# A change to a kernel

A Trainium2 kernel in raw Bass. Each change is traced through the code before it is run; then its result is given, and at the end why.

## The inputs

From the reference program:

~~~python
kernel_name = 'mk_prb_d1_jaxref_r8_6e9a6e'
~~~

The reference program's inputs, by name, type and shape:

~~~text
L0_attn_x: float32 [16, 256, 256]
L0_attn_wq: float32 [256, 256]
L0_attn_wk: float32 [256, 256]
L0_attn_wv: float32 [256, 256]
L0_attn_wo: float32 [256, 256]
L0_attn_fq1_w: float32 [16, 16]
L0_attn_fq1_b: float32 [16]
L0_attn_fq2_w: float32 [16, 16]
L0_attn_fq2_b: float32 [16]
L0_attn_fk1_w: float32 [16, 16]
L0_attn_fk1_b: float32 [16]
L0_attn_fk2_w: float32 [16, 16]
L0_attn_fk2_b: float32 [16]
L0_attn_norm_w: float32 [16]
L0_ffn_router_w: float32 [8, 256]
L0_ffn_gate_w: float32 [8, 512, 256]
L0_ffn_up_w: float32 [8, 512, 256]
L0_ffn_down_w: float32 [8, 256, 512]
~~~

## The kernel

This version passes the check below. Parts that the changes do not touch are left out, as marked.

~~~python
from contextlib import ExitStack
import concourse.bass as bass
from concourse import mybir
from concourse.alu_op_type import AluOpType as ALU
F32 = mybir.dt.float32
F32R = mybir.dt.float32r
BF16 = mybir.dt.bfloat16
I32 = mybir.dt.int32
U32 = mybir.dt.uint32
ACT = mybir.ActivationFunctionType
X_AXIS = mybir.AxisListType.X
P = 128
NT = 4096
D = 256
KC = D // P
BLK = 512
NBLK = NT // BLK
TT = BLK // P
DK = 16
HH = P // DK
PAIRS = HH // 2
NE = 8
NI = 512
IC = NI // P
TOP_P = 0.9
LN_EPS = 1e-5
RMS_EPS = 1e-5
AUG = D + NE
# ... lines 29 to 34 stand in the diff
NGROUP = 2 * 2 * PAIRS
NS = 2
LAG = 2
DMA = 16
def group(i):
    return i // (2 * PAIRS), i // PAIRS % 2, i % PAIRS
class Chain:
    def __init__(self, eng, sem, base=None):
        self.eng, self.sem, self.base, self.n = eng, sem, base, 0
    def link(self, ins):
        ins.then_inc(self.sem, 1)
        self.n += 1
        self.eng.wait_ge(self.sem, self.n if self.base is None else self.base + self.n)
class TileCounts:
    def __init__(self, eng, n_tiles):
        self.eng, self.n_tiles = eng, n_tiles
        self.present = eng.alloc_register("tiles_of_expert")
        self.following = eng.alloc_register("tiles_of_next")
# ... lines 53 to 62 stand in the diff
    ctx = ExitStack()
    with ctx:
        def sb(name, shape, dt=F32):
            return ctx.enter_context(nc.sbuf_tensor(name, shape, dt))
        def ps(name, shape, dt=F32):
            return ctx.enter_context(nc.psum_tensor(name, shape, dt))
        def sem(name):
# ... lines 70 to 72 left out
        table = nc.dram_tensor("gather_table", [NT, AUG], F32, kind="Internal").ap()
# ... lines 74 to 78 left out
        before = sb("before", [P, P], BF16)
        ones_bf = sb("ones_bf", [P, P], BF16)
        lo_iota = sb("lo_iota", [P, P])
        hi_iota = sb("hi_iota", [P, NT // P])
# ... lines 83 to 89 left out
        wqk_hi = sb("wqk_hi", [P, 4, KC, D], F32R)
        wqk_lo = sb("wqk_lo", [P, 4, KC, D], F32R)
        wvr_hi = sb("wvr_hi", [P, KC, AUG], F32R)
        wvr_lo = sb("wvr_lo", [P, KC, AUG], F32R)
        wo_hi = sb("wo_hi", [P, KC, D], F32R)
        wo_lo = sb("wo_lo", [P, KC, D], F32R)
        feat = sb("feat", [P, 4, P])
        w_raw = sb("w_raw", [P, WE])
        w_hi = [sb(f"w_hi{i}", [P, WE], F32R) for i in range(2)]
        w_lo = [sb(f"w_lo{i}", [P, WE], F32R) for i in range(2)]
# ... lines 100 to 102 left out
        idx_acc = sb("idx_acc", [P, NE, 2, NT // P])
        idx_all = sb("idx_all", [P, NE * (NT // P)], U32)
        n_tiles = sb("n_tiles", [1, NE + 1], I32)
# ... lines 106 to 108 left out
        xa = sb1("xa", [P, TT, D])
# ... lines 110 to 118 left out
        xna = sb1("xna", [P, TT, AUG])
# ... lines 120 to 132 left out
        on = sb1("on", [P, 2, BLK])
        on_hi = sb1("on_hi", [P, 2, BLK], F32R)
        on_lo = sb1("on_lo", [P, 2, BLK], F32R)
        xr = sb1("xr", [P, TT, D])
        yout = sb1("yout", [P, TT, D])
# ... lines 138 to 152 left out
        oh_hi = sb1("oh_hi", [P, TT * NE, NT // P])
        oh_rhs = sb1("oh_rhs", [P, TT * NE, 2, NT // P], BF16)
# ... lines 155 to 158 left out
        idx_f = sb2("idx_f", [P, NE, NT // P])
        cnt_i = sb2("cnt_i", [1, NE], I32)
        xg = sb2("xg", [P, SUB, AUG])
        g_idx = sb2("g_idx", [P, SUB], U32)
        s_idx = sb2("s_idx", [P, SUB], U32)
        gT_hi = sb2("gT_hi", [P, KC, FT], F32R)
        gT_lo = sb2("gT_lo", [P, KC, FT], F32R)
        sg = sb2("sg", [P, IC, FT])
        h = sb2("h", [P, IC, FT])
        h_hi = sb2("h_hi", [P, IC, FT], F32R)
        h_lo = sb2("h_lo", [P, IC, FT], F32R)
        ybuf = sb2("ybuf", [P, SUB, D])
        w_tok = sb2("w_tok", [P, (NE * MAX_TILES + 1) * SUB * NE])
        A = [ps(f"A{i}", [P, 512]) for i in range(4)]
        S = [ps(f"S{i}", [P, 512]) for i in range(2)]
# ... lines 174 to 179 left out
        ms_bank = A[1]
        xt_banks = [A[2], A[0]]
        scores_banks = S
        O = [ps(f"O{i}", [P, 512]) for i in range(2)]
        names = ("small_in vo_in natural masks counts feat_ok fused_ps fused_ok split_ok setup_dve setup_act "
                 "x_in xn_ok xt_ps xhi_ok xlo_ok lg_ok proj_ps t2_ok qk_ok v_ps v_ok kf_ok kt_ps kt_ok kv_ps kv_ok "
                 "s_ps s_ok pv_ps sq_ok ms_ps ro_ok var_ok rs0_ok ln_x_ok ln_o_ok on_ok onhi_ok onlo_ok wo_ps xr_in yout_free y_ok "
# ... lines 187 to 193 stand in the diff
         s_ps, s_ok, pv_ps, sq_ok, ms_ps, ro_ok, var_ok, rs0_ok, ln_x_ok, ln_o_ok, on_ok, onhi_ok, onlo_ok, wo_ps, xr_in, yout_free, y_ok,
# ... lines 195 to 201 stand in the diff
        down0 = 2 * KC * NI
        def bank_gu(ic):
            return (A[1], A[2], A[3], S[0])[ic]
        block = ctx.enter_context(nc.Block())
        @block.sync
        def _(sp):
            sp.dma_start(xa[:, :, :], x_blk[0]).then_inc(x_in, DMA)
            sp.dma_start(smalls[:, :], small).then_inc(small_in, DMA)
            sp.dma_start(nat, wqk_nat).then_inc(natural, DMA)
            sp.dma_start(wvr_raw, wvr).then_inc(vo_in, DMA)
            sp.dma_start(wo_raw, wo).then_inc(vo_in, DMA)
            sp.wait_ge(split_ok, 2)
            sp.dma_start(w_raw[:, :], wffn[0]).then_inc(w_in, DMA)
            sp.wait_ge(xn_ok, 1)
            sp.dma_start(xa[:, :, :], x_blk[1]).then_inc(x_in, DMA)
            def first_half(s, first, more):
                if not first:
                    sp.wait_ge(y_ok, 2 * s)
                    sp.dma_start(xr[:, :, :], x_blk[s - 1]).then_inc(xr_in, DMA)
                sp.wait_ge(w_ok, s + 1)
                sp.dma_start(table_blk[s], xna[:, :, :]).then_inc(table_in, DMA)
                if not first:
                    sp.wait_ge(y_ok, 2 * s + 2)
                    sp.dma_start(out_blk[s - 1], yout[:, :, :]).then_inc(yout_free, DMA)
                if more:
                    sp.wait_ge(xn_ok, s + 2)
# ... lines 228 to 234 stand in the diff
            first_half(NBLK - 2, False, False)
            first_half(NBLK - 1, False, False)
            sp.wait_ge(y_ok, 2 * NBLK)
            sp.dma_start(xr[:, :, :], x_blk[NBLK - 1]).then_inc(xr_in, DMA)
# ... lines 239 to 245 stand in the diff
            g = nc.gpsimd
            g.memset(ident[:, :], 0.0).then_inc(pool_step, 1)
            g.memset(head_mask[:, :, :], 1.0).then_inc(pool_step, 1)
            g.memset(causal[:, :], 1.0).then_inc(pool_step, 1)
            g.memset(before[:, :], 1.0).then_inc(pool_step, 1)
            g.memset(lower_e[:, :, :], 1.0).then_inc(pool_step, 1)
            pool.wait_ge(pool_step, 5)
# ... lines 253 to 266 left out
            g.tensor_scalar(head_mean[:, :], head_mask[:, :, :].rearrange("p h d -> p (h d)"), 1.0 / DK, None,
                            ALU.mult).then_inc(masks, 1)
# ... lines 269 to 271 left out
            g.iota(hi_iota[:, :], pattern=[[P, NT // P]], base=0, channel_multiplier=0,
                   allow_small_or_imprecise_dtypes=True)
            g.iota(part[:, :], pattern=[[0, 1]], base=0, channel_multiplier=1, allow_small_or_imprecise_dtypes=True)
            g.iota(from_end[:, :], pattern=[[-P, TT]], base=NT - 1, channel_multiplier=-1,
# ... lines 276 to 281 left out
            g.memset(yout[:, 0, 0:1], 0.0).then_inc(yout_free, DMA)
            def first_keys(s, half):
# ... lines 284 to 286 left out
                g.tensor_tensor(kf[:, half, :, :], first[0], first[1], ALU.add).then_inc(kf_ok, 1)
            def outputs_low(s, half):
                pool.wait_ge(onhi_ok, 2 * s + half + 1)
                g.tensor_tensor(on_lo[:, half, :], on[:, half, :], on_hi[:, half, :].bitcast(F32),
                                ALU.subtract).then_inc(onlo_ok, 1)
            def low_piece(par, c0):
                whi = w_hi[par][:, bass.ds(c0, PW)]
# ... lines 294 to 303 stand in the diff
                    pool.wait_ge(yout_free, 2 * DMA)
                    g.iota(s_idx[:, :], pattern=[[P, SUB]], base=0, channel_multiplier=1).then_inc(pool_step, 1)
# ... lines 306 to 312 stand in the diff
                    outputs_low(s - 1, 1)
                first_keys(s, 1)
                if last:
                    for piece in range(PIECES):
                        pool.wait_ge(whi_ok, piece + 1)
                        low_piece(0, piece * PW)
# ... lines 319 to 325 left out
            with pool.Fori(0, NBLK - 2) as s:
# ... lines 327 to 334 left out
            step = pool.alloc_register("pool_steps")
            pool.reg_mov(step, 13)
            def link(ins):
                ins.then_inc(pool_step, 1)
                pool.wait_ge(pool_step, pool.snap(step) + 1)
                pool.reg_add(step, step, 1)
                pool.sem_inc(pool_gate, 1)
            pool.wait_ge(tab_ok, 1)
            pool.wait_ge(table_in, DMA * NBLK)
# ... lines 344 to 351 stand in the diff
                n = pool.snap(done)
                pool.wait_ge(xg_free, n + 1)
                pool.wait_ge(wt_ok, n + 1)
                pool.sem_inc(pool_gate, 1)
                link(g.tensor_copy(g_idx[:, :], idx_all[:, bass.ds(col, SUB)]))
                for sub in range(SUB):
                    pool.indirect_dma_start(
# ... lines 359 to 415 stand in the diff
            a.preload_act_table_set("natural_log_exp_and_others")
            def token_rstd(s):
                act.wait_ge(var_ok, s + 1)
                a.activation(ln_x[:, :], var_eps[:, :], ACT.Ln).then_inc(ln_x_ok, 1)
                act.wait_ge(ln_x_ok, s + 1)
                a.activation(rstd_x[:, :], ln_x[:, :], ACT.Exp, scale=-0.5).then_inc(rs0_ok, 1)
            def head_rstd(s, half):
# ... lines 423 to 425 left out
                a.activation(rstd_o[:, half, :], ln_o[:, half, :], ACT.Exp, scale=-0.5).then_inc(ro_ok, 1)
            def heads_hi(s, half):
                act.wait_ge(on_ok, 2 * s + half + 1)
                a.activation(on_hi[:, half, :], on[:, half, :], ACT.Copy).then_inc(onhi_ok, 1)
            def front(s, banks=xt_banks):
                for c in range(KC):
                    act.wait_ge(xt_ps, KC * s + c + 1)
                    a.activation(xT_hi[:, c, :], banks[c][:, :], ACT.Copy).then_inc(xhi_ok, 1)
            def one_hot_tokens(s):
                act.wait_ge(slot_ok, s + 1)
                a.activation(oh_rhs[:, :, 0, :], oh_hi[:, :, :], ACT.Copy, scale=part[:, 0:1])
                for t in range(TT):
                    e = slice(t * NE, (t + 1) * NE)
                    last = a.activation(oh_rhs[:, e, 1, :], oh_hi[:, e, :], ACT.Copy, scale=tile_no[:, t:t + 1])
                last.then_inc(oh_ok, 1)
            def keys2(s, half):
                act.wait_ge(proj_ps, 4 * s + (1, 4)[half])
                for par in range(2):
                    a.activation(t2k[:, half, par, :], k_banks[half][1][:, :], ACT.Identity, bias=parity_b[:, par:par + 1],
                                 scale=parity[:, par:par + 1]).then_inc(t2_ok, 1)
            def queries2(s, half):
                act.wait_ge(proj_ps, 4 * s + half + 2)
                a.activation(t2q[:, half, :], q_banks[half][1][:, :], ACT.Identity, bias=bq2[:, 0:1],
                             scale=DK ** -0.5).then_inc(t2_ok, 1)
            def high_piece(par, c0):
                a.activation(w_hi[par][:, bass.ds(c0, PW)], w_raw[:, bass.ds(c0, PW)], ACT.Copy).then_inc(whi_ok, 1)
            def values_out(s, t):
                act.wait_ge(v_ps, TT * s + (1, 3, 2, 4)[t])
                a.activation(vz[:, t, :, 0:4:3, :], values_banks[t][:, 0:D].rearrange("p (g e d) -> p g e d", e=2, d=DK),
                             ACT.Copy).then_inc(v_ok, 1)
            def keys_by_token(s, half):
                act.wait_ge(kt_ps, 2 * s + half + 1)
                a.activation(k_tok[:, half, :, :].rearrange("p b m -> p (b m)"), kt_banks[half][:, 0:2 * P],
                             ACT.Copy).then_inc(kt_ok, 1)
            def squares(s, half):
                act.wait_ge(pv_ps, NGROUP * s + NGROUP // 2 * (half + 1))
                a.activation(sq[:, half, :], O[half][:, :], ACT.Square).then_inc(sq_ok, 1)
            def first_half(s, first, last):
# ... lines 464 to 481 left out
                if last:
                    act.wait_ge(w_in, DMA)
                    for piece in range(PIECES):
                        high_piece(0, piece * PW)
# ... lines 486 to 496 left out
            for f in range(4):
# ... lines 498 to 500 left out
                a.activation(wqk_hi[:, f, :, :].rearrange("p c n -> p (c n)"), A[f][:, :], ACT.Copy).then_inc(setup_act, 1)
# ... lines 502 to 506 left out
            with act.Fori(0, NBLK - 2) as s:
                second_half(s, False)
                first_half(s + 1, False, False)
            second_half(NBLK - 2, False)
            first_half(NBLK - 1, False, True)
            second_half(NBLK - 1, True)
            squares(NBLK - 1, 1)
            head_rstd(NBLK - 1, 1)
            heads_hi(NBLK - 1, 1)
            one_hot_tokens(NBLK - 1)
# ... lines 517 to 569 stand in the diff
            chain_reg = dve.alloc_register("dve_base")
            dve.reg_mov(chain_reg, 0)
            def norm_stats(s, chain):
                dve.wait_ge(x_in, DMA * s + DMA)
                for t in range(TT):
                    last = v.bn_stats(stats[:, t, :], xa[:, t, :])
                chain.link(last)
                dve.sem_inc(dve_gate, 1)
                for t in range(TT):
                    last = v.bn_aggr(mv[:, t, :], stats[:, t, :])
                chain.link(last)
                v.tensor_scalar(var_eps[:, :], mv[:, :, 1], LN_EPS, None, ALU.add).then_inc(var_ok, 1)
            def norm_refine(s, chain):
                dve.wait_ge(rs0_ok, s + 1)
                chain.link(v.tensor_tensor(newton[:, :], rstd_x[:, :], rstd_x[:, :], ALU.mult))
                chain.link(v.tensor_tensor(newton[:, :], newton[:, :], var_eps[:, :], ALU.mult))
                chain.link(v.tensor_scalar(newton[:, :], newton[:, :], -0.5, 1.5, ALU.mult, ALU.add))
                chain.link(v.tensor_tensor(rstd_x[:, :], rstd_x[:, :], newton[:, :], ALU.mult))
            def norm_apply(s, first=False):
                if not first:
                    dve.wait_ge(table_in, DMA * s)
                    dve.wait_ge(xt_ps, KC * s)
                for t in range(TT):
                    last = v.tensor_scalar(xna[:, t, 0:D], xa[:, t, :], mv[:, t, 0:1], rstd_x[:, t:t + 1],
                                           ALU.subtract, ALU.mult)
                last.then_inc(xn_ok, 1)
            def tokens_low(s, c, banks=xt_banks):
                dve.wait_ge(xhi_ok, KC * s + c + 1)
                v.tensor_tensor(xT_lo[:, c, :], banks[c][:, :], xT_hi[:, c, :].bitcast(F32), ALU.subtract).then_inc(xlo_ok, 1)
            def logits_out(s, half):
                dve.wait_ge(v_ok, TT * s + 2 * half + 2)
                v.tensor_copy(lg[:, half, :], values_banks[half][:, D:AUG])
                v.tensor_copy(lg[:, half + 2, :], values_banks[half + 2][:, D:AUG]).then_inc(lg_ok, 1)
            def queries(s, half):
                dve.wait_ge(t2_ok, 6 * s + half + 3)
                v.scalar_tensor_tensor(q[:, half, :], q_banks[half][0][:, :], smalls[:, 4 * DK:4 * DK + 1], t2q[:, half, :],
                                       ALU.add, ALU.mult).then_inc(qk_ok, 1)
            def keys(s, half):
                for par in range(2):
                    dve.wait_ge(t2_ok, 6 * s + (1, 5)[half] + par)
                    v.scalar_tensor_tensor(kz[:, half, par, :], k_banks[half][0][:, :], smalls[:, 4 * DK + 2:4 * DK + 3],
                                           t2k[:, half, par, :], ALU.add, ALU.mult).then_inc(qk_ok, 1)
            def masked_scores(s, i):
                dve.wait_ge(s_ps, NGROUP * s + i + 1)
                v.tensor_tensor(s_sb[:, i % NS, :, :], scores_banks[i % NS][:, :].rearrange("p (n c) -> p n c", n=4),
                                causal[:, :].unsqueeze(1).to_broadcast([P, 4, P]), ALU.mult).then_inc(s_ok, 1)
            def softmax_head(s, chain):
                dve.wait_ge(lg_ok, 2 * s + 2)
                chain.link(v.tensor_reduce(mx[:, :], lg[:, :, :], axis=X_AXIS, op=ALU.max))
                v.tensor_tensor(ls[:, :, :], lg[:, :, :], mx[:, :].unsqueeze(2).to_broadcast([P, TT, NE]),
                                ALU.subtract).then_inc(ls_ok, 1)
            def softmax_tail(s, chain):
                dve.wait_ge(ex_ok, s + 1)
                chain.link(v.tensor_reduce(sm[:, :], ex[:, :, :], axis=X_AXIS, op=ALU.add))
                chain.link(v.reciprocal(sm[:, :], sm[:, :]))
                chain.link(v.tensor_tensor(pr[:, :, :], ex[:, :, :], sm[:, :].unsqueeze(2).to_broadcast([P, TT, NE]),
                                           ALU.mult))
            def choose(s, step, chain):
                pf = pr[:, :, :].unsqueeze(2).to_broadcast([P, TT, NE, NE])
                pe = pr[:, :, :].unsqueeze(3).to_broadcast([P, TT, NE, NE])
                if step == 0:
                    v.tensor_tensor(c_gt[:, :, :, :], pf, pe, ALU.is_gt)
                    chain.link(v.tensor_tensor(c_eq[:, :, :, :], pf, pe, ALU.is_equal))
                if step == 1:
                    chain.link(v.tensor_tensor(c_eq[:, :, :, :], c_eq[:, :, :, :],
                                               lower_e[:, :, :].unsqueeze(1).to_broadcast([P, TT, NE, NE]), ALU.mult))
                    chain.link(v.tensor_tensor(c_gt[:, :, :, :], c_gt[:, :, :, :], c_eq[:, :, :, :], ALU.add))
                if step == 2:
                    chain.link(v.tensor_tensor(c_gt[:, :, :, :], c_gt[:, :, :, :], pf, ALU.mult))
                    chain.link(v.tensor_reduce(cum[:, :, :], c_gt[:, :, :, :], axis=X_AXIS, op=ALU.add))
                    chain.link(v.tensor_scalar(keep[:, :, :], cum[:, :, :], TOP_P, None, ALU.is_le))
                    v.tensor_copy(sel[:, :, :], keep[:, :, :]).then_inc(sel_ok, 1)
                    v.tensor_tensor(xna[:, :, D:AUG], pr[:, :, :], keep[:, :, :], ALU.mult).then_inc(w_ok, 1)
            def slots(s, step, chain):
                if step == 0:
                    dve.wait_ge(rank_ps, s + 1)
                    for t in range(TT):
                        chain.link(v.tensor_tensor(base[:, t + 1, :], base[:, t, :],
                                                   rank_bank[:, TT * NE + t * NE:TT * NE + (t + 1) * NE], ALU.add))
                    v.tensor_tensor(slot[:, :, :], rank_bank[:, 0:TT * NE].rearrange("p (t e) -> p t e", t=TT),
                                    base[:, 0:TT, :], ALU.add).then_inc(rank_ok, 1)
                    return
                chain.link(v.tensor_scalar(keep[:, :, :], keep[:, :, :], -1.0, 1.0, ALU.mult, ALU.add))
                chain.link(v.tensor_tensor(keep[:, :, :], keep[:, :, :],
                                           from_end[:, :].unsqueeze(2).to_broadcast([P, TT, NE]), ALU.mult))
                dve.wait_ge(rank_ok, s + 1)
                chain.link(v.tensor_tensor(slot[:, :, :], slot[:, :, :], keep[:, :, :], ALU.add))
                chain.link(v.tensor_copy(slot_i[:, :, :], slot[:, :, :]))
                chain.link(v.tensor_scalar(lo_i[:, :, :], slot_i[:, :, :], P - 1, None, ALU.bitwise_and))
                chain.link(v.tensor_copy(slot_lo[:, :, :], lo_i[:, :, :]))
                chain.link(v.tensor_tensor(slot_hi[:, :, :], slot[:, :, :], slot_lo[:, :, :], ALU.subtract))
                n = TT * NE
                hi = slot_hi[:, :, :].rearrange("p t e -> p (t e)")
                v.tensor_tensor(oh_hi[:, :, :], hi_iota[:, :].unsqueeze(1).to_broadcast([P, n, NT // P]),
                                hi.unsqueeze(2).to_broadcast([P, n, NT // P]), ALU.is_equal).then_inc(slot_ok, 1)
                v.tensor_scalar(from_end[:, :], from_end[:, :], float(-BLK), None, ALU.add)
                chain.link(v.tensor_copy(base[:, 0, :], base[:, TT, :]))
            def one_hot(s, t):
                ins = v.tensor_tensor(oh_lo[:, t * NE:(t + 1) * NE, :], lo_iota[:, :].unsqueeze(1).to_broadcast([P, NE, P]),
# ... lines 669 to 671 left out
            def head_norm(s, half, chain):
                dve.wait_ge(ro_ok, 2 * s + half + 1)
                v.tensor_tensor(on[:, half, :], O[half][:, :], rstd_o[:, half, :], ALU.mult).then_inc(on_ok, 1)
            def state(s, half):
                dve.wait_ge(kv_ps, 2 * s + half + 1)
                v.tensor_tensor(kv[:, half, :, :], kt_banks[half][:, 2 * P:4 * P].rearrange("p (n m) -> p n m", n=2),
                                head_mask[:, :, :].rearrange("p h d -> p (h d)").unsqueeze(1).to_broadcast([P, 2, P]),
                                ALU.mult).then_inc(kv_ok, 1)
            def add_residual(s, i):
                if i == 0:
                    dve.wait_ge(xr_in, DMA * s + DMA)
                    dve.wait_ge(yout_free, DMA * s + DMA)
                dve.wait_ge(wo_ps, 2 * s + i + 1)
                v.tensor_tensor(yout[:, 2 * i:2 * i + 2, :], wo_banks[i][:, :].rearrange("p (t d) -> p t d", t=2),
                                xr[:, 2 * i:2 * i + 2, :], ALU.add).then_inc(y_ok, 1)
            def add_indices(s):
                dve.wait_ge(idx_ps, s + 1)
                v.tensor_tensor(idx_acc[:, :, :, :].rearrange("p e a n -> p (e a n)"),
                                idx_bank[:, :], idx_acc[:, :, :, :].rearrange("p e a n -> p (e a n)"),
                                ALU.add).then_inc(idx_ok, 1)
                v.tensor_scalar(tile_no[:, :], tile_no[:, :], float(TT), None, ALU.add)
# ... lines 693 to 756 left out
            dve.wait_ge(small_in, DMA)
            dve.wait_ge(masks, 1)
            for f in range(4):
                v.tensor_tensor(feat[:, f, :].rearrange("p (h d) -> p h d", h=HH), head_mask[:, :, :],
                                smalls[:, f * DK:(f + 1) * DK].unsqueeze(1).to_broadcast([P, HH, DK]),
                                ALU.mult).then_inc(feat_ok, 1)
            norm_refine(0, chain)
            norm_apply(0, True)
            for par in range(2):
                last = v.tensor_reduce(parity[:, par:par + 1], head_mask[:, par:HH:2, 0:1].rearrange("p h d -> p d h"),
                                       axis=X_AXIS, op=ALU.add)
            chain.link(last)
            v.tensor_scalar(parity_b[:, :], parity[:, :], smalls[:, 4 * DK + 3:4 * DK + 4], None, ALU.mult)
            v.tensor_scalar(bq2[:, :], smalls[:, 4 * DK + 1:4 * DK + 2], DK ** -0.5, None,
                            ALU.mult).then_inc(setup_dve, 1)
            for c in range(KC):
                tokens_low(0, c, S)
            for f in range(4):
                dve.wait_ge(setup_act, f + 1)
                v.tensor_tensor(wqk_lo[:, f, :, :].rearrange("p c n -> p (c n)"), A[f][:, :],
                                wqk_hi[:, f, :, :].rearrange("p c n -> p (c n)").bitcast(F32),
                                ALU.subtract).then_inc(fused_ok, 1)
            dve.wait_ge(vo_in, 2 * DMA)
            for c in range(KC):
                last = v.tensor_scalar(wo_raw[:, c, :], wo_raw[:, c, :], smalls[:, 4 * DK + 4:4 * DK + 5], None,
                                       ALU.mult)
            chain.link(last)
            v.tensor_copy(wvr_hi[:, :, :], wvr_raw)
            chain.link(v.tensor_copy(wo_hi[:, :, :], wo_raw))
            v.tensor_tensor(wvr_lo[:, :, :], wvr_raw, wvr_hi[:, :, :].bitcast(F32), ALU.subtract)
            v.tensor_tensor(wo_lo[:, :, :], wo_raw, wo_hi[:, :, :].bitcast(F32), ALU.subtract).then_inc(split_ok, 1)
# ... lines 788 to 793 left out
            dve.reg_mov(chain_reg, chain.n)
            with dve.Fori(0, NBLK - 2) as s:
                chain = Chain(dve, dve_step, dve.snap(chain_reg))
                second_half(s, False, chain)
                first_half(s + 1, False, False, chain)
                dve.reg_add(chain_reg, chain_reg, chain.n)
            chain = Chain(dve, dve_step, dve.snap(chain_reg))
# ... lines 801 to 804 left out
            one_hot(NBLK - 1, 3)
            add_indices(NBLK - 1)
            dve.wait_ge(idx_ok, NBLK + 1)
            dve.wait_ge(table_in, DMA * NBLK)
            chain.link(v.scalar_tensor_tensor(idx_f[:, :, :], idx_acc[:, :, 1, :], float(P), idx_acc[:, :, 0, :],
                                              ALU.mult, ALU.add))
            v.tensor_copy(idx_all[:, :], idx_f[:, :, :].rearrange("p e n -> p (e n)"))
# ... lines 812 to 856 stand in the diff
            def product(out_ap, l_hi, l_lo, r_hi, r_lo, n, k):
                mm(out_ap, l_hi, r_hi, start=(k == 0), stop=False)
                mm(out_ap, l_hi, r_lo, start=False, stop=False)
                return mm(out_ap, l_lo, r_hi, start=False, stop=(k == n - 1))
            def transposes(s, c, banks=xt_banks):
                pe.wait_ge(xn_ok, s + 1)
# ... lines 863 to 870 left out
            def values_logits(s, t):
                tok = slice(t * P, (t + 1) * P)
                for c in range(KC):
                    o = product(values_banks[t][:, 0:AUG], xT_hi[:, c, tok], xT_lo[:, c, tok],
# ... lines 875 to 887 left out
            def values(s, i, first=False):
# ... lines 889 to 895 left out
                if chunk == 1 and g == 0:
                    pe.wait_ge(kv_ok, 2 * s + half + 1)
                    for b in range(2):
                        second = slice((2 * b + 1) * P, (2 * b + 2) * P)
                        mm(O[half][:, second], kv[:, half, b, :], q[:, half, second], start=False, stop=True,
                           skip_group_check=True)
                pe.wait_ge(s_ok, NGROUP * s + i + 1)
                for n in range(4):
                    t, par = n // 2 * 2 + chunk, n % 2
                    w = vz[:, t, half * PAIRS + g, 2 * par:2 * par + 2, :].rearrange("p a d -> p (a d)")
                    last = mm(O[half][32 * g:32 * g + 32, t * P:(t + 1) * P], w, s_sb[:, i % NS, n, :],
# ... lines 907 to 920 left out
            def output_projection(s, i):
                pe.wait_ge(onlo_ok, 2 * s + 2)
                for t in (2 * i, 2 * i + 1):
                    tok = slice(t * P, (t + 1) * P)
                    for half in range(2):
                        o = product(wo_banks[i][:, t % 2 * D:(t % 2 + 1) * D], on_hi[:, half, tok], on_lo[:, half, tok],
# ... lines 927 to 1014 left out
            pe.wait_ge(natural, DMA)
            for f in range(4):
                pe.wait_ge(feat_ok, f + 1)
                for kc in range(KC):
                    for hc in range(2):
                        last = mm(A[f][:, kc * D + hc * P:kc * D + hc * P + P], nat[:, f // 2, hc, kc * P:(kc + 1) * P],
# ... lines 1021 to 1026 left out
            pe.nop().then_inc(split_ok, 1)
# ... lines 1028 to 1033 left out
            with pe.Fori(0, NBLK - 2) as s:
# ... lines 1035 to 1037 left out
            first_half(NBLK - 1, False)
            second_half(NBLK - 1, True)
            pe.wait_ge(ln_o_ok, 2 * NBLK - 1)
            mean_squares(NBLK - 1, 1)
            output_projection(NBLK - 1, 0)
            pe.wait_ge(idx_ok, NBLK)
            slot_tokens(NBLK - 1)
# ... lines 1045 to 1050 stand in the diff
            def tokens(n):
                pe.wait_ge(gathered, n * (SUB * DMA) + SUB * DMA)
                for c in range(KC):
                    for sub in range(SUB):
                        last = nc.tensor.transpose(A[0][:, c * FT + sub * P:c * FT + (sub + 1) * P],
                                                   xg[:, sub, c * P:(c + 1) * P], ident[:, :])
                last.then_inc(xg_free, 1)
            tokens(0)
            pe.wait_ge(y_ok, 2 * NBLK + 2)
            tiles = TileCounts(pe, n_tiles)
            with pe.Fori(0, NE // 2) as ep:
                for par in range(2):
                    n = tiles.now()
                    tiles.load_next(ep * 2 + (par + 1))
                    pe.wait_ge(wsplit, ep * (2 * PIECES) + PIECES * (par + 1))
                    pe.sem_inc(pe_gate, 1)
                    with pe.Fori(0, n):
                        t = pe.snap(done)
                        pe.wait_ge(glo_ok, t + 1)
                        for ic in range(IC):
                            pe.wait_ge(h_free, t * IC + (ic + 1))
                            for m in range(2):
                                for c in range(KC):
                                    w = slice(m * KC * NI + c * NI + ic * P, m * KC * NI + c * NI + (ic + 1) * P)
                                    last = product(bank_gu(ic)[:, m * FT:(m + 1) * FT], w_hi[par][:, w], w_lo[par][:, w],
# ... lines 1076 to 1083 stand in the diff
                            for sub in range(SUB):
                                tok = slice(sub * P, (sub + 1) * P)
                                last = product(O[sub][:, 0:D], h_hi[:, ic, tok], h_lo[:, ic, tok],
                                               w_hi[par][:, w], w_lo[par][:, w], IC, ic)
                                if ic == IC - 1:
                                    last.then_inc(y_ps, 1)
                        pe.reg_add(done, done, 1)
                    tiles.step()
def kernel(**inputs):
# ... lines 1093 to 1098 left out
    arrays = {
        "x": a["x"].reshape(NT, D),
# ... lines 1101 to 1105 left out
        "wffn": np.concatenate([
# ... lines 1107 to 1113 left out
    out = nc.dram_tensor("out", [NT, D], F32, kind="ExternalOutput").ap()
# ... lines 1115 to 1117 left out
~~~

## The check

Each version is built for the chip and then run in the instruction-level simulator with its race detector on. The run must end, and the outputs must be finite and agree with the reference within bounds. A version can fail by a data race, a semaphore race, a deadlock, NaN or inf, wrong values, a read of memory that it has not written, or a refusal by the build. The simulator fills memory that was never written with NaN and refuses most reads of bytes that still belong to an earlier tile.

## Change 1, to the kernel above

~~~diff
--- before.py
+++ after.py
@@ -29,6 +29,7 @@
 FT = 256
 SUB = FT // P
 MAX_TILES = NT // FT
+MIN_TILES = 2
 WE = KC * NI * 2 + IC * D
 PIECES = 4
 PW = WE // PIECES
@@ -53,10 +54,10 @@
         self.load_next(0)
         self.step()
     def load_next(self, e):
-        n = self.eng.value_load(self.n_tiles[0:1, bass.ds(e, 1)], min_val=1, max_val=MAX_TILES)
+        n = self.eng.value_load(self.n_tiles[0:1, bass.ds(e, 1)], min_val=MIN_TILES, max_val=MAX_TILES)
         self.eng.reg_mov(self.following, n)
     def now(self):
-        return self.eng.snap(self.present, min_val=1, max_val=MAX_TILES)
+        return self.eng.snap(self.present, min_val=MIN_TILES, max_val=MAX_TILES)
     def step(self):
         self.eng.reg_mov(self.present, self.following)
 def build(nc, x, wqk_nat, small, wvr, wo, wffn, out):
@@ -187,7 +188,7 @@
                  "ls_ok ex_ok sel_ok rank_ps rank_ok slot_ok lo_ok oh_ok idx_ps idx_ok w_ok table_in "
                  "dve_step pool_step tab_ok w_in wsplit "
                  "gathered xg_free ghi_ok glo_ok gu_ps silu_ok h_free hhi_ok hlo_ok y_ps ya_ok yd_ok "
-                 "wt_ok scattered pool_gate dve_gate pe_gate act_gate whi_ok")
+                 "wt_ok scattered_a scattered_b pool_gate dve_gate pe_gate act_gate whi_ok")
         sems = {n: sem(n) for n in names.split()}
         (small_in, vo_in, natural, masks, counts, feat_ok, fused_ps, fused_ok, split_ok, setup_dve, setup_act,
          x_in, xn_ok, xt_ps, xhi_ok, xlo_ok, lg_ok, proj_ps, t2_ok, qk_ok, v_ps, v_ok, kf_ok, kt_ps, kt_ok, kv_ps, kv_ok,
@@ -195,7 +196,7 @@
          ls_ok, ex_ok, sel_ok, rank_ps, rank_ok, slot_ok, lo_ok, oh_ok, idx_ps, idx_ok, w_ok, table_in,
          dve_step, pool_step, tab_ok, w_in, wsplit,
          gathered, xg_free, ghi_ok, glo_ok, gu_ps, silu_ok, h_free, hhi_ok, hlo_ok, y_ps, ya_ok, yd_ok,
-         wt_ok, scattered, pool_gate, dve_gate, pe_gate, act_gate, whi_ok) = [sems[n] for n in names.split()]
+         wt_ok, scattered_a, scattered_b, pool_gate, dve_gate, pe_gate, act_gate, whi_ok) = [sems[n] for n in names.split()]
         nat = w_raw[:, 0:2 * KC * D].rearrange("p (m c k) -> p m c k", m=2, c=KC)
         wvr_raw = w_raw[:, 2 * KC * D:2 * KC * D + KC * AUG].rearrange("p (c k) -> p c k", c=KC)
         wo_raw = w_raw[:, 2 * KC * D + KC * AUG:3 * KC * D + KC * AUG].rearrange("p (c k) -> p c k", c=KC)
@@ -228,7 +229,7 @@
                     sp.dma_start(xa[:, :, :], x_blk[s + 2]).then_inc(x_in, DMA)
             def next_weights(e):
                 sp.wait_ge(wsplit, PIECES * e)
-                sp.dma_start(w_raw[:, :], wffn[e]).then_inc(w_in, DMA)
+                sp.dma_start(w_raw[:, :], wffn[min(e, NE - 1)]).then_inc(w_in, DMA)
             first_half(0, True, True)
             with sp.Fori(0, NBLK - 3) as s:
                 first_half(s + 1, False, True)
@@ -239,7 +240,7 @@
             next_weights(1)
             sp.wait_ge(y_ok, 2 * NBLK + 2)
             sp.dma_start(out_blk[NBLK - 1], yout[:, :, :]).then_inc(yout_free, DMA)
-            for e in range(2, NE):
+            for e in range(2, NE + 1):
                 next_weights(e)
         @block.gpsimd
         def _(pool):
@@ -294,10 +295,10 @@
                 g.tensor_tensor(w_lo[par][:, bass.ds(c0, PW)], w_raw[:, bass.ds(c0, PW)], whi.bitcast(F32),
                                 ALU.subtract).then_inc(wsplit, 1)
             def add_rows():
-                for sub in range(SUB):
+                for sub, landed in enumerate((scattered_a, scattered_b)):
                     pool.indirect_dma_start(
                         out=out, out_offset=bass.IndirectOffsetOnAxis(ap=s_idx[:, sub:sub + 1], axis=0),
-                        in_=ybuf[:, sub, :], in_offset=None, compute_op=ALU.add).then_inc(scattered, DMA)
+                        in_=ybuf[:, sub, :], in_offset=None, compute_op=ALU.add).then_inc(landed, DMA)
             def add_zeros(n):
                 if n == 0:
                     pool.wait_ge(xn_ok, NBLK)
@@ -306,7 +307,8 @@
                     g.memset(ybuf[:, :, :], 0.0).then_inc(pool_step, 1)
                     pool.wait_ge(pool_step, 13)
                 else:
-                    pool.wait_ge(scattered, n * (SUB * DMA))
+                    pool.wait_ge(scattered_a, n * DMA)
+                    pool.wait_ge(scattered_b, n * DMA)
                 add_rows()
             def first_half(s, first, last):
                 if not first:
@@ -344,8 +346,6 @@
             done = pool.alloc_register("tiles_done")
             col1 = pool.alloc_register("col1")
             col2 = pool.alloc_register("col2")
-            pieces = pool.alloc_register("pieces")
-            piece_col = pool.alloc_register("piece_col")
             for r in (done, col1, col2):
                 pool.reg_mov(r, 0)
             def gather(col):
@@ -359,57 +359,38 @@
                         out=xg[:, sub, :], out_offset=None, in_=table,
                         in_offset=bass.IndirectOffsetOnAxis(ap=g_idx[:, sub:sub + 1], axis=0)).then_inc(gathered, DMA)
             def scatter():
-                pool.wait_ge(yout_free, DMA * (NBLK + 1))
                 n = pool.snap(done)
-                pool.wait_ge(ya_ok, n + 1)
-                pool.wait_ge(yd_ok, n + 1)
-                pool.wait_ge(scattered, (n + 1) * (SUB * DMA))
+                pool.wait_ge(scattered_a, (n + 1) * DMA)
+                pool.wait_ge(scattered_b, (n + 1) * DMA)
                 pool.sem_inc(pool_gate, 1)
                 link(g.tensor_copy(s_idx[:, :], idx_all[:, bass.ds(pool.snap(col2, min_val=0, max_val=NE * (NT // P) - SUB), SUB)]))
+                pool.wait_ge(ya_ok, n)
+                pool.wait_ge(yd_ok, n)
+                pool.sem_inc(pool_gate, 1)
                 add_rows()
+            pool.wait_ge(yout_free, DMA * (NBLK + 1))
             tiles = TileCounts(pool, n_tiles)
-            with pool.Fori(0, NE // 2) as ep:
-                for par in range(2):
-                    pool.reg_mov(pieces, PIECES)
-                    if par == 1:
-                        with pool.If(ep > NE // 2 - 2):
-                            pool.reg_mov(pieces, 0)
-                        pool.sem_inc(pool_gate, 1)
-                    n = tiles.now()
-                    tiles.load_next(ep * 2 + (par + 1))
-                    with pool.Fori(0, n) as j:
-                        col = pool.snap(ep * (2 * NT // P) + (par * (NT // P)) + j * SUB)
-                        gather(col)
-                        with pool.If(pool.snap(done) > LAG - 1):
-                            scatter()
-                        pool.sem_inc(pool_gate, 1)
-                        pool.reg_add(done, done, 1)
-                        pool.reg_mov(col2, col1)
-                        pool.reg_mov(col1, col)
-                        with pool.If(j > 0):
-                            with pool.If(j < pool.snap(pieces) + 1):
-                                pool.wait_ge(whi_ok, ep * (2 * PIECES) + PIECES * (par + 1) + j)
-                                pool.sem_inc(pool_gate, 1)
-                                pool.reg_mov(piece_col, j * PW - PW)
-                                low_piece(1 - par, pool.snap(piece_col, min_val=0, max_val=(PIECES - 1) * PW))
-                            pool.sem_inc(pool_gate, 1)
-                        pool.sem_inc(pool_gate, 1)
-                    with pool.If(n < PIECES + 1):
-                        for piece in range(PIECES):
-                            with pool.If(n + PIECES - pool.snap(pieces) < piece + 2):
-                                pool.wait_ge(whi_ok, ep * (2 * PIECES) + (PIECES * (par + 1) + 1 + piece))
-                                pool.sem_inc(pool_gate, 1)
-                                low_piece(1 - par, piece * PW)
-                            pool.sem_inc(pool_gate, 1)
+            with pool.Fori(0, NE) as e:
+                n = tiles.now()
+                tiles.load_next(e + 1)
+                with pool.Fori(0, n) as j:
+                    col = pool.snap(e * (NT // P) + j * SUB)
+                    gather(col)
+                    with pool.If(pool.snap(done) > LAG - 1):
+                        scatter()
                     pool.sem_inc(pool_gate, 1)
-                    tiles.step()
+                    pool.reg_add(done, done, 1)
+                    pool.reg_mov(col2, col1)
+                    pool.reg_mov(col1, col)
+                tiles.step()
             gather(0)
             scatter()
             pool.reg_add(done, done, 1)
             pool.reg_mov(col2, col1)
             scatter()
             pool.reg_add(done, done, 1)
-            pool.wait_ge(scattered, (pool.snap(done) + 1) * (SUB * DMA))
+            pool.wait_ge(scattered_a, (pool.snap(done) + 1) * DMA)
+            pool.wait_ge(scattered_b, (pool.snap(done) + 1) * DMA)
         @block.scalar
         def _(act):
             a = nc.scalar
@@ -517,53 +498,47 @@
             a.preload_act_table_set("silu_and_others")
             done = act.alloc_register("act_tiles")
             act.reg_mov(done, 0)
-            pieces = act.alloc_register("act_pieces")
-            piece_col = act.alloc_register("act_piece_col")
+            wcol = act.alloc_register("act_weight_col")
+            act.reg_mov(wcol, 0)
             def tokens_hi(n):
                 act.wait_ge(xg_free, n + 2)
                 a.activation(gT_hi[:, :, :].rearrange("p c t -> p (c t)"), A[0][:, :], ACT.Copy).then_inc(ghi_ok, 1)
+                a.activation(w_tok[:, bass.ds(n * (SUB * NE), SUB * NE)].rearrange("p (a e) -> p a e", a=SUB),
+                             xg[:, :, D:AUG], ACT.Copy).then_inc(wt_ok, 1)
+            def outputs_a(t):
+                act.wait_ge(y_ps, t * SUB + 1)
+                act.wait_ge(scattered_a, (t + 2) * DMA)
+                c = act.snap(wcol, min_val=0, max_val=NE * MAX_TILES * SUB * NE)
+                a.activation(ybuf[:, 0, :], O[0][:, 0:D], ACT.Copy, scale=w_tok[:, bass.ds(c, 1)]).then_inc(ya_ok, 1)
+            def tile(e):
+                t = act.snap(done, min_val=0, max_val=NE * MAX_TILES - 1)
+                for ic in range(IC):
+                    act.wait_ge(gu_ps, t * IC + (ic + 1))
+                    a.activation(sg[:, ic, :], bank_gu(ic)[:, 0:FT], ACT.Silu).then_inc(silu_ok, 1)
+                    act.wait_ge(h_free, t * IC + (ic + 1 + IC))
+                    a.activation(h_hi[:, ic, :], h[:, ic, :], ACT.Copy).then_inc(hhi_ok, 1)
+                    if ic == 1:
+                        outputs_a(t)
+                tokens_hi(t + 1)
+                act.reg_mov(wcol, t * (SUB * NE) + e)
+                act.reg_add(done, done, 1)
             tokens_hi(0)
             tiles = TileCounts(act, n_tiles)
             with act.Fori(0, NE // 2) as ep:
                 for par in range(2):
-                    act.reg_mov(pieces, PIECES)
-                    if par == 1:
-                        with act.If(ep > NE // 2 - 2):
-                            act.reg_mov(pieces, 0)
-                        act.sem_inc(act_gate, 1)
                     n = tiles.now()
                     tiles.load_next(ep * 2 + (par + 1))
-                    def next_weights():
-                        act.wait_ge(yd_ok, act.snap(done) + 2)
-                        act.wait_ge(w_in, (ep * 2 + (par + 2)) * DMA)
-                        act.sem_inc(act_gate, 1)
-                    with act.Fori(0, n) as j:
-                        with act.If(j < act.snap(pieces)):
-                            next_weights()
-                            act.reg_mov(piece_col, j * PW)
-                            high_piece(1 - par, act.snap(piece_col, min_val=0, max_val=(PIECES - 1) * PW))
-                            with act.If(n < PIECES):
-                                with act.If(n - j < 2):
-                                    for piece in range(1, PIECES):
-                                        with act.If(n < piece + 1):
-                                            high_piece(1 - par, piece * PW)
-                                        act.sem_inc(act_gate, 1)
-                                act.sem_inc(act_gate, 1)
-                            act.sem_inc(act_gate, 1)
-                        act.sem_inc(act_gate, 1)
-                        t = act.snap(done, min_val=0, max_val=NE * MAX_TILES - 1)
-                        for ic in range(IC):
-                            act.wait_ge(gu_ps, t * IC + (ic + 1))
-                            a.activation(sg[:, ic, :], bank_gu(ic)[:, 0:FT], ACT.Silu).then_inc(silu_ok, 1)
-                            act.wait_ge(h_free, t * IC + (ic + 1 + IC))
-                            a.activation(h_hi[:, ic, :], h[:, ic, :], ACT.Copy).then_inc(hhi_ok, 1)
-                        tokens_hi(t + 1)
-                        act.wait_ge(y_ps, t * SUB + 1)
-                        act.wait_ge(scattered, (t + 3) * (SUB * DMA))
-                        a.activation(ybuf[:, 0, :], O[0][:, 0:D], ACT.Copy,
-                                     scale=w_tok[:, bass.ds(t * (SUB * NE) + (ep * 2 + par), 1)]).then_inc(ya_ok, 1)
-                        act.reg_add(done, done, 1)
+                    act.wait_ge(w_in, (ep * 2 + (par + 2)) * DMA)
+                    act.sem_inc(act_gate, 1)
+                    for piece in range(PIECES // 2):
+                        high_piece(1 - par, piece * PW)
+                    tile(ep * 2 + par)
+                    for piece in range(PIECES // 2, PIECES):
+                        high_piece(1 - par, piece * PW)
+                    with act.Fori(1, n):
+                        tile(ep * 2 + par)
                     tiles.step()
+            outputs_a(act.snap(done, min_val=0, max_val=NE * MAX_TILES))
         @block.vector
         def _(dve):
             v = nc.vector
@@ -812,45 +787,60 @@
             chain.link(v.tensor_scalar(cum[0:1, 0, :], base[0:1, 0, :], float(FT - 1), None, ALU.add))
             chain.link(v.tensor_copy(cnt_i[:, :], cum[0:1, 0, :]))
             chain.link(v.tensor_scalar(cnt_i[:, :], cnt_i[:, :], FT.bit_length() - 1, None, ALU.arith_shift_right))
-            chain.link(v.memset(n_tiles[:, NE:NE + 1], 1))
-            chain.link(v.tensor_scalar(n_tiles[:, 0:NE], cnt_i[:, :], 1, None, ALU.max))
-            v.memset(h[:, :, 2:3], 0.0).then_inc(ya_ok, 2)
+            chain.link(v.memset(n_tiles[:, NE:NE + 1], MIN_TILES))
+            chain.link(v.tensor_scalar(n_tiles[:, 0:NE], cnt_i[:, :], MIN_TILES, None, ALU.max))
             v.memset(h[:, :, 0:1], 0.0).then_inc(h_free, IC)
-            v.memset(h[:, :, 1:2], 0.0).then_inc(yd_ok, 2)
             v.memset(h[:, :, 3:4], 0.0).then_inc(wt_ok, 1)
             v.memset(h[:, :, 4:5], 0.0).then_inc(tab_ok, 1)
             for i in range(2):
                 add_residual(NBLK - 1, i)
             done = dve.alloc_register("dve_tiles")
             dve.reg_mov(done, 0)
+            wcol = dve.alloc_register("dve_weight_col")
+            dve.reg_mov(wcol, 0)
             def tokens_lo(n):
                 dve.wait_ge(ghi_ok, n + 1)
                 v.tensor_tensor(gT_lo[:, :, :].rearrange("p c t -> p (c t)"), A[0][:, :],
                                 gT_hi[:, :, :].rearrange("p c t -> p (c t)").bitcast(F32), ALU.subtract).then_inc(glo_ok, 1)
-                v.tensor_copy(w_tok[:, bass.ds(n * (SUB * NE), SUB * NE)].rearrange("p (a e) -> p a e", a=SUB),
-                              xg[:, :, D:AUG]).then_inc(wt_ok, 1)
+            def outputs_b(t):
+                dve.wait_ge(y_ps, t * SUB + 2)
+                dve.wait_ge(scattered_b, (t + 2) * DMA)
+                dve.wait_ge(wt_ok, t + 1)
+                c = dve.snap(wcol, min_val=0, max_val=NE * MAX_TILES * SUB * NE - NE)
+                v.tensor_scalar(ybuf[:, 1, :], O[1][:, 0:D], w_tok[:, bass.ds(c + NE, 1)], None, ALU.mult).then_inc(yd_ok, 1)
+            def tile(e):
+                t = dve.snap(done, min_val=0, max_val=NE * MAX_TILES - 1)
+                for ic in range(IC):
+                    dve.wait_ge(silu_ok, t * IC + (ic + 1))
+                    v.tensor_tensor(h[:, ic, :], sg[:, ic, :], bank_gu(ic)[:, FT:2 * FT], ALU.mult).then_inc(h_free, 1)
+                    dve.wait_ge(hhi_ok, t * IC + (ic + 1))
+                    v.tensor_tensor(h_lo[:, ic, :], h[:, ic, :], h_hi[:, ic, :].bitcast(F32),
+                                    ALU.subtract).then_inc(hlo_ok, 1)
+                    if ic == 1:
+                        outputs_b(t)
+                tokens_lo(t + 1)
+                dve.reg_mov(wcol, t * (SUB * NE) + e)
+                dve.reg_add(done, done, 1)
+            def low_piece(par, c0, n):
+                dve.wait_ge(whi_ok, n)
+                whi = w_hi[par][:, bass.ds(c0, PW)]
+                v.tensor_tensor(w_lo[par][:, bass.ds(c0, PW)], w_raw[:, bass.ds(c0, PW)], whi.bitcast(F32),
+                                ALU.subtract).then_inc(wsplit, 1)
             tokens_lo(0)
             tiles = TileCounts(dve, n_tiles)
             with dve.Fori(0, NE // 2) as ep:
                 for par in range(2):
                     n = tiles.now()
                     tiles.load_next(ep * 2 + (par + 1))
-                    with dve.Fori(0, n):
-                        t = dve.snap(done, min_val=0, max_val=NE * MAX_TILES - 1)
-                        for ic in range(IC):
-                            dve.wait_ge(silu_ok, t * IC + (ic + 1))
-                            v.tensor_tensor(h[:, ic, :], sg[:, ic, :], bank_gu(ic)[:, FT:2 * FT], ALU.mult).then_inc(h_free, 1)
-                            dve.wait_ge(hhi_ok, t * IC + (ic + 1))
-                            v.tensor_tensor(h_lo[:, ic, :], h[:, ic, :], h_hi[:, ic, :].bitcast(F32),
-                                            ALU.subtract).then_inc(hlo_ok, 1)
-                        tokens_lo(t + 1)
-                        dve.wait_ge(y_ps, t * SUB + 2)
-                        dve.wait_ge(scattered, (t + 3) * (SUB * DMA))
-                        v.tensor_scalar(ybuf[:, 1, :], O[1][:, 0:D],
-                                        w_tok[:, bass.ds(t * (SUB * NE) + (NE + par) + ep * 2, 1)], None,
-                                        ALU.mult).then_inc(yd_ok, 1)
-                        dve.reg_add(done, done, 1)
+                    for piece in range(PIECES // 2):
+                        low_piece(1 - par, piece * PW, ep * (2 * PIECES) + (PIECES * (par + 1) + 1 + piece))
+                    tile(ep * 2 + par)
+                    for piece in range(PIECES // 2, PIECES):
+                        low_piece(1 - par, piece * PW, ep * (2 * PIECES) + (PIECES * (par + 1) + 1 + piece))
+                    with dve.Fori(1, n):
+                        tile(ep * 2 + par)
                     tiles.step()
+            outputs_b(dve.snap(done, min_val=0, max_val=NE * MAX_TILES))
         @block.tensor
         def _(pe):
             mm = nc.tensor.matmul
@@ -1045,6 +1035,7 @@
             pe.wait_ge(ln_o_ok, 2 * NBLK)
             output_projection(NBLK - 1, 1)
             pe.nop().then_inc(xg_free, 1)
+            pe.nop().then_inc(y_ps, SUB)
             pe.wait_ge(tab_ok, 1)
             done = pe.alloc_register("pe_tiles")
             pe.reg_mov(done, 0)
@@ -1076,8 +1067,8 @@
                                                    gT_hi[:, c, :], gT_lo[:, c, :], KC, c)
                             last.then_inc(gu_ps, 1)
                         tokens(t + 1)
-                        pe.wait_ge(ya_ok, t + 2)
-                        pe.wait_ge(yd_ok, t + 2)
+                        pe.wait_ge(ya_ok, t + 1)
+                        pe.wait_ge(yd_ok, t + 1)
                         for ic in range(IC):
                             pe.wait_ge(hlo_ok, t * IC + (ic + 1))
                             w = slice(down0 + ic * D, down0 + (ic + 1) * D)
~~~

### Trace

1. Hunks in order.
   - `MIN_TILES = 2` becomes the bound of `value_load` and `snap`, and the floor of `n_tiles`.
   - `scattered` splits into `scattered_a` and `scattered_b`, one per sub.
   - SP loads a ninth weight block, `wffn[min(e, NE - 1)]`.
   - `add_rows` and `add_zeros` use the two semaphores.
   - Pool's tile loop loses the weight pieces; its `yout_free` wait moves before the loop; `scatter` waits `ya_ok, n`.
   - ACT takes the `w_tok` copy, defers `ybuf[:, 0]` by one tile (`outputs_a`), and splits w_hi two pieces before and two after an expert's first tile.
   - DVE drops the `ya_ok`/`yd_ok` seeds, adds `outputs_b`, and takes w_lo.
   - PE seeds `y_ps` by 2 and waits `ya_ok, t + 1`.

2. Does a floor of 2 tiles give bad rows? Unselected tokens get slots from the far end (`from_end`), and their weight is `pr * keep` = 0, so padding rows add zero. `Fori(1, n)` always has a trip. Columns: e=7, j=15 gives 7*32+30 = 254, and 254+2 = 256 = NE*32. Closed.

3. Can weights be overwritten under PE? WE = 2048+1024 = 3072 and PW = 768. Pieces 0 and 1 cover 0..1535, gate/up only (`down0` = 2048). When expert e starts, ACT has met `gu_ps` for ic=3 of tile t-1, so gate/up is finished there. Pieces 2 and 3 follow `tile`, whose `gu_ps` comes from matmuls after tile t-1's down products; the Trainium skill's TensorE page says MATMULs complete in program order. DVE has the same cover through `silu_ok`, plus `whi_ok`. Closed for both halves.

4. Weight counts. Expert e waits `w_in` at (e+2)*16. For e=0 that is loads 0 and 1; for e=7 it is nine loads, and SP's range(2, 9) supplies block 8 after `wsplit` 32, reached during expert 6. Pool gives `wsplit` 1..4. DVE's first increment needs `whi_ok` 5, hence `w_in` 32, hence `wsplit` 4 already met, so the two incrementers are ordered.

5. Output pipeline, T tiles. `outputs_a(t)` stores tile t-1. t=0: `y_ps` 1 is met by the PE nop (2). t=1: 3, met by tile 0. PE tile t waits `ya_ok` t+1, so O[0] is rewritten only after `outputs_a(t)`; `yd_ok` does likewise for O[1]. Pool's scatter at done=2 waits `ya_ok` 2, which is tile 0's data, and `col2` is then tile 0's column. Last: the scatter at T+1 waits T+1, met by the trailing `outputs_a(T)`. Does a cycle exist? `outputs_a(n-1)` needs scatters 0..n-3, issued at done ≤ n-1; gather n precedes scatter n. None is found.

6. Does the moved `yout_free` wait hang? It needs the last `add_residual` and the SP store. PE's output projections come before `tokens(0)`, and DVE's adds before `tokens_lo(0)`. SP needs `wsplit` 4, which Pool gives earlier. Closed; it also puts every w_tok write after the last use of xr and yout.

7. w_tok: `tokens_hi(0)` writes columns 0..15; n=128 ends at 2064 = 129*16. wcol = 16t+e, at most 2039, and DVE adds 8. At t=0 DVE's `wt_ok, 1` is its own seed, but `silu_ok` follows the copy on ACT's strict FIFO. ACT's own read follows the round trip silu, h_free 5. For t ≥ 1, gather t waited `wt_ok` t+1, and ACT then met `xg_free` t+2. `wt_ok` gets DVE's seed first, since gather 0 waits for it. Closed. O[0] and O[1] hold finite attention data at t=0.

8. How many zero scatters precede the first real one? The old scatter at done=2 waited `(n + 1) * (SUB * DMA)` = 96, which only Pool can reach, so at least three `add_rows`. The final wait, done = T+2, asks for T+3 groups: T tiles plus exactly three. All uses of the old name stand in the diff, so no left-out line waits for the third group. The new scatter at done=2 waits 48 on each semaphore, which agrees.

9. Is ybuf free when `outputs_a(t)` writes it? The wait is `(t + 2) * DMA`. t=1: 48, three zero groups landed, free. t=2: 64, three plus tile 0, free. Last, t=T: T+2, through tile T-2, free. t=0: 32, only two groups landed. `add_zeros(2)` itself starts its third `add_rows` after both semaphores reach 32, so ACT's wait is already satisfied when that DMA is issued. That DMA reads `ybuf[:, 0, :]` as `in_` while ACT writes `ybuf[:, 0, :]` from O[0]. `outputs_b(0)` does the same to `ybuf[:, 1, :]` with `scattered_b` at 32. The old code waited `(t + 3)`, 96 at t=0, so the cover is lost only for the new dummy write.

10. Does another path order them? Pool meets 48 only at done=2, and that scatter needs `ya_ok` 2, after both writes of outputs 0 and 1. Neither ACT nor DVE gets news of the third group by semaphore before t=1. The remaining path is gather 0, issued later by Pool and awaited through `gathered`. The Trainium skill's DMA page says a later descriptor of one queue on one SDMA engine implies that an earlier one finished reading, so on the chip this path may order the read. The same page names the completion semaphore as the ordering an author has, and no semaphore of the third group is awaited. In time the zero groups probably finish long before tile 0, so values would come out right; the objection is the unawaited access.

11. Weighing. Counts, bounds, weights and the deadlock check close. The only fault is the first trip of `outputs_a` and `outputs_b`, one group short on `scattered_a` and `scattered_b`, against the third zero scatter's read of ybuf. A detector that credits only semaphores reports it on every schedule; one that credits queue order through gather 0 would let it pass. The forecast is a data race on ybuf, with moderate confidence.

Verdict before the run: it fails with a data race (chance of passing: 45 in 100).

### Result

The version passed the check. It also gave the right result on a Trainium2 chip.

## Why change 1 passed

A near version failed with a data race:

~~~text
RaceCondition: Single-core race (core 0)
WRITE(s_idx) without proper synchronization with prior op READ(s_idx) that updates scattered_a to 64, but this WRITE only waited on scattered_a >= 48.
Prior Instruction I-346 :  PL DMACopy out=[dt.float32@out_set:[[256, 4096], [1, 256]]] in=[dt.float32@ybuf_set:[[512, 128], [1, 256]], dt.uint32@s_idx_set:[[2, 128], [1, 1]], R[Pool_last_index_344]] queue=qPoolDynamic mode=Copy oob_is_err=True cce_op=AluOpType.add single_packet=False ant_dge_precooked=False  update:S[scattered_a]+=16
[cut]
~~~

From that version to this one:

~~~diff
--- before.py
+++ after.py
@@ -360,6 +360,9 @@
                         in_offset=bass.IndirectOffsetOnAxis(ap=g_idx[:, sub:sub + 1], axis=0)).then_inc(gathered, DMA)
             def scatter():
+                n = pool.snap(done)
+                pool.wait_ge(scattered_a, (n + 1) * DMA)
+                pool.wait_ge(scattered_b, (n + 1) * DMA)
+                pool.sem_inc(pool_gate, 1)
                 link(g.tensor_copy(s_idx[:, :], idx_all[:, bass.ds(pool.snap(col2, min_val=0, max_val=NE * (NT // P) - SUB), SUB)]))
-                n = pool.snap(done)
                 pool.wait_ge(ya_ok, n)
                 pool.wait_ge(yd_ok, n)
~~~

`add_rows` reads `s_idx` and `ybuf`, and `scatter` rewrites `s_idx` on every trip after the second. The guard is `pool.wait_ge(scattered_a, (n + 1) * DMA)` and its `scattered_b` twin, placed ahead of `link(g.tensor_copy(s_idx[:, :], ...` with `n` read before them. The rule comes from the code and the message: the earlier read must be known complete before the write, and here awaiting the increment by which that read reports shows it.

With three zero groups, as the old waits imply, the scatter at `done` 2 raises `scattered_a` to 64, and the one at `done` 3 must await (3+1)*16 = 64. The near version lacked exactly these waits. Its message says "updates scattered_a to 64" but "only waited on scattered_a >= 48". The 48 is likely what `ya_ok` 2 carries, since `outputs_a(1)` waits (1+2)*16. News of 64 comes with `ya_ok` 3, awaited only after the write.

The other thin place is `outputs_a(0)`, which awaits 32, a count that does not cover the third zero group's read of `ybuf`. Gather 0 is issued later on the same Pool queue, and `tokens_hi(0)` runs only after `gathered`. The Trainium skill's DMA page says a later completion on one queue of one SDMA engine means the earlier descriptor has finished reading. That this is what satisfied the detector is likely, not shown.

The trace in hindsight. Steps 9 to 11 went wrong, though the counts of step 9 hold: that the DMA reads "while ACT writes", and that the cover is lost, do not follow from them. Step 10 found the path through gather 0, then set it aside because "no semaphore of the third group is awaited", assuming without support that only that semaphore counts. The hazard is a write after a read, and the cited rule covers finished reads. The chain is printed, except for the calls of `add_zeros`, which must stand in left-out lines before the printed tile loop: third `add_rows`, gather 0, `pe.wait_ge(gathered, ...)`, `xg_free` 2, `tokens_hi(0)`, `outputs_a(0)`; DVE joins through `ghi_ok`. SWDGE posts from all 16 engines, so the full count covers each. Step 11's "reports it on every schedule" was said only of a detector that credits semaphores alone, and leaning to that detector was unsupported; its "only fault" was no fault, as this version ran clean in the simulator and right on the chip.

Step 8 counted 48 at `done` 2 correctly but never asked which access that wait protects: the rewrite of `s_idx`, the change's riskiest place. The other counts in steps 2 to 7 hold.

To carry over. When a DMA's waits are moved or loosened, recount for each buffer it reads which wait precedes the next write. For a write after a DMA's read, also follow any later awaited DMA of the same queue, whose completion the Trainium skill's DMA page ties to the earlier read per SDMA engine.
